# A change to a kernel

A Trainium2 kernel in raw Bass. Each change is traced through the code before it is run; then its result is given, and at the end why.

## The inputs

The reference program's inputs, by name, type and shape:

~~~text
x: float32 [1, 256, 512]
ctx_512: float32 [1, 4096, 128]
L0_xattn_Wq: float32 [2048, 512]
L0_xattn_w_kc_q: float32 [16, 128, 384]
L0_xattn_w_kc_kv: float32 [16, 128, 128]
L0_xattn_W_qr: float32 [16, 384, 64]
L0_xattn_W_kr: float32 [16, 128, 64]
L0_xattn_Wo: float32 [512, 2048]
L0_attn_ln_w: float32 [512]
L0_attn_ln_b: float32 [512]
L0_attn_W_in: float32 [512, 1536]
L0_attn_W_out: float32 [512, 512]
L0_ffn_w1: float32 [1408, 512]
L0_ffn_w2: float32 [512, 1408]
L0_ffn_w3: float32 [1408, 512]
~~~

## The kernel

This version passes the check below. Parts that the changes do not touch are left out, as marked.

~~~python
import concourse.bass as bass
from concourse import mybir
from contextlib import ExitStack
TOK = 256
TT = TOK // 128
DM = 512
DK = DM // 128
KEYS = 4096
DC = 128
XH = 16
HK = 128
DCQ = 384
# ... lines 13 to 20 left out
FC = FF // 128
EPS = 1e-5
# ... lines 23 to 35 stand in the diff
    HPARTS = ((0, 6 * 128), (6 * 128, FF))
    ASCALE = float(DH) ** -0.5
    ctx = ExitStack()
    with ctx:
        A = 16512
        B = A + 64 * KB
        C = B + 32 * KB
        D = C + 32 * KB
        EF = D + 32 * KB
        G = EF + 28 * KB
        def at(name, offset, shape, dt=f32):
            return nc.alloc_sbuf_tensor_at(name, shape, dt, offset=offset)
# ... lines 48 to 52 left out
        stage = at("stage", A + 36 * KB, [128, 2, 4, 512])
        qrope = at("qrope", A + 52 * KB, [128, 2, QC * TOK])
        qrot = at("qrot", A + 58 * KB, [128, 2, QC * TOK])
        wqr_sb = at("wqr_sb", EF, [128, 2, XH // 2 * QC, 2 * RR])
        qrT = at("qrT", EF + 24 * KB, [128, 2, TOK])
        qhk = at("qhk", D + 16 * KB, [128, XH, TOK])
        wq_hi = [at(f"wq_hi{k}", o, [128, DK, 2 * HK], f32r) for k, o in enumerate((B + 28 * KB, C + 12 * KB))]
# ... lines 60 to 74 stand in the diff
        wo_lo = at("wo_lo", B, [128, XH, DM], f32r)
        wo_hi = at("wo_hi", A, [128, XH, DM], f32r)
        winq_sb = at("winq_sb", C, [128, DK, DM])
        wink_sb = at("wink_sb", C + 8 * KB, [128, DK, DM])
        winv_sb = at("winv_sb", EF, [128, DK, DM])
        wout_sb = at("wout_sb", D, [128, FG, DM])
        h1 = at("h1", A + 54 * KB, [128, TT, DM])
# ... lines 82 to 102 left out
        def small(name, shape, dt=f32):
            size = 4 if dt == f32 or dt == f32r else 2
            for n in shape[1:]:
                size *= n
            t = at(name, off[0], shape, dt)
            off[0] += (size + 31) // 32 * 32
            return t
        x_sb = small("x_sb", [128, TT, DM])
        shared = off[0]
        hTn = small("hTn", [128, DK, TOK])
        hT_hi = at("hT_hi", shared, [128, DK, TOK], f32r)
        qcur = at("qcur", shared, [128, 2, 2, TOK], f32r)
        ident = small("ident", [128, 128])
# ... lines 116 to 123 stand in the diff
        qsin_sb = at("qsin_sb", tables + 3 * KB, [128, QC * TOK])
        rot_tmp = at("rot_tmp", tables, [128, 512])
        z0 = at("z0", C + 28 * KB, [128, TT, DM])
        st = small("st", [128, TT, 6])
        mv = small("mv", [128, TT, 2])
        ve = small("ve", [128, TT])
        sd = small("sd", [128, TT])
        eps = small("eps", [128, 1])
        rs = small("rs", [128, TT])
        nt = small("nt", [128, TT])
# ... lines 134 to 141 stand in the diff
        az = small("az", [128, 8, HPG])
        arz = small("arz", [128, 8, HPG])
        wpart = small("wpart", [128, 3, 4])
        wtot = small("wtot", [128, 3])
        wmean = small("wmean", [128, 3])
        wscale = small("wscale", [128, 3])
        hmax = small("hmax", [128, TT, 3])
# ... lines 149 to 157 left out
        def bank(n, a=0, b=512):
            return ps[:, n * 512 + a:n * 512 + b]
        def sem(name):
            return ctx.enter_context(nc.semaphore(name))
# ... lines 162 to 164 left out
        ao_done = sem("ao_done")
# ... lines 166 to 173 stand in the diff
        const_step = sem("const_step")
        ctxc_done = sem("ctxc_done")
        ctxl_hi_done = sem("ctxl_hi_done")
# ... lines 177 to 183 stand in the diff
        final_done = sem("final_done")
# ... lines 185 to 194 left out
        hi_done = sem("hi_done")
# ... lines 196 to 199 left out
        kh_done = sem("kh_done")
        kl_done = sem("kl_done")
        kmul_done = sem("kmul_done")
# ... lines 203 to 212 stand in the diff
        qcur_done = sem("qcur_done")
# ... lines 214 to 220 left out
        ql_done = sem("ql_done")
# ... lines 222 to 224 left out
        qrot_done = sem("qrot_done")
# ... lines 226 to 228 left out
        rz_done = sem("rz_done")
# ... lines 230 to 236 left out
        vh_done = sem("vh_done")
        vl_done = sem("vl_done")
        vt_done = sem("vt_done")
# ... lines 240 to 266 left out
        zsum_done = sem("zsum_done")
        kbd_done = [sem(f"kbd_done{k}") for k in range(2)]
# ... lines 269 to 289 stand in the diff
            return w[:, 2 * q // WQG % 2, :, first:first + 2 * HK]
        def score_bank(s):
            return 2 - s // 2 % 2 * 2
        def last_turn(i):
            return isinstance(i, int) and i == XH // 2
        def k_rows(copy, t, a):
            part = slice(a * DH, (a + 1) * DH)
# ... lines 297 to 299 left out
        def _(sp):
# ... lines 301 to 307 left out
                sp.dma_start(wkcq_sb[:, g % 2], wkcq[:, g * WQG:(g + 1) * WQG, :]).then_inc(wkcq_in[g], 16)
# ... lines 309 to 315 stand in the diff
                sp.dma_start(s[0:64, 1], ctxT[64:128, blk]).then_inc(ctx_in[n % 2], 16)
# ... lines 317 to 319 left out
            def load_wqr(k):
                part = slice(k * XH // 4 * QC, (k + 1) * XH // 4 * QC)
# ... lines 322 to 344 left out
            for n in range(4, NCH):
# ... lines 346 to 348 left out
            sp.dma_start(lnp[:, 0], ln_w).then_inc(lnp_in, 16)
# ... lines 350 to 360 stand in the diff
            sp.dma_start(winv_sb[:, :, :], w_v).then_inc(win_in, 16)
# ... lines 362 to 371 left out
        def _(pool):
            nc.gpsimd.memset(ident[:, :], 0.0).then_inc(const_step, 1)
# ... lines 374 to 378 left out
            nc.gpsimd.memset(ones[:, :], 1.0).then_inc(const_done, 1)
# ... lines 380 to 382 left out
            def query_sum(h):
                if 0 <= h < XH:
                    pool.wait_ge(qrot_done, 5 * (h + 1))
                    nc.gpsimd.tensor_tensor(qrope[:, h % 2], qrope[:, h % 2], qrot[:, h % 2],
                                            ALU.add).then_inc(qrope_done, 1)
            for p in range(STEPS):
                if p == 3:
                    query_sum(p - 2)
                if p % 2 == 1 and 0 <= (p - 3) // 2 < NCH:
# ... lines 392 to 394 left out
                    nc.gpsimd.tensor_tensor(s[:, 0], s[:, 0], s[:, 2], ALU.mult).then_inc(kmul_done, 1)
                    nc.gpsimd.tensor_tensor(s[:, 1], s[:, 1], s[:, 3], ALU.mult).then_inc(kmul_done, 1)
                if p != 3:
                    query_sum(p - 2)
            def head_queries(h, par):
                wait(pool, scores_done, 8 * (h - 1))
# ... lines 401 to 405 left out
            pool.wait_ge(ql_done, 1)
            head_queries(1, 1)
            pool.wait_ge(ql_done, XH // 2)
# ... lines 409 to 411 left out
            pool.wait_ge(av_done, 16 * XH)
# ... lines 413 to 415 left out
            for t in range(TT):
                pool.wait_ge(z_done, TT + 2 * t + 1)
                nc.gpsimd.tensor_tensor(x_sb[:, t, :], x_sb[:, t, :], h1[:, t, :], ALU.add).then_inc(x2_done, 1)
# ... lines 419 to 422 left out
            def weight_round(j, wf, wb):
                pool.wait_ge(wmagic_done, j + 1)
                nc.gpsimd.tensor_scalar(wb[:, :], wf[:, :], -MAGIC, 1.0, ALU.add, ALU.mult).then_inc(wround_done, 1)
# ... lines 426 to 439 left out
        def _(pe):
            def transposes(dst, src, n, idn=ident):
                for c in range(n):
                    last = nc.tensor.transpose(dst[:, c * 128:(c + 1) * 128], src[:, c * 128:(c + 1) * 128], idn[:, :])
                return last
# ... lines 445 to 450 left out
            def keep_busy(n, b):
                for _ in range(n):
# ... lines 453 to 456 left out
            def value_product(n):
# ... lines 458 to 464 stand in the diff
                                            ctx_c[:, 2 * n + a, :], start=True, stop=True)
                last.then_inc(ctxl_ps, 1)
            def output_product(t, h):
# ... lines 468 to 470 left out
                tok = slice(t * 128, (t + 1) * 128)
                nc.tensor.matmul(bank(2 + t), ctxl_hi[:, h, tok], wo_hi[:, h, :], start=(h == 0), stop=False)
                nc.tensor.matmul(bank(2 + t), ctxl_hi[:, h, tok], wo_lo[:, h, :], start=False, stop=False)
# ... lines 474 to 480 stand in the diff
                    if j == 0 and r % 2 == 0:
# ... lines 482 to 485 left out
                    if first_turn and r == 0:
                        pe.wait_ge(kh_done, j + 1)
                        pe.wait_ge(kl_done, j + 1)
                    if first_turn and s == 0:
# ... lines 490 to 496 stand in the diff
                    q = [qcur[:, r // 2, x, r % 2 * 128:r % 2 * 128 + 128] for x in range(2)]
                    key = slice(j * 512, (j + 1) * 512)
                    nc.tensor.matmul(o, q[0], KH[:, key], start=True, stop=False)
                    nc.tensor.matmul(o, q[0], KL[:, key], start=False, stop=False)
# ... lines 501 to 543 stand in the diff
                    output_product(0, PRODUCT_STEPS.index(s))
            pe.wait_ge(z_done, TT)
            token_transposes(z0, 0, zT_done)
            for p in range(STEPS):
                if p % 2 == 0 and p < XH:
                    q = p // 2
                    wait(pe, qhk_copied, q)
# ... lines 551 to 553 left out
                    for a in range(2):
                        head = slice(a * HK, (a + 1) * HK)
                        for c in range(DK):
# ... lines 557 to 559 left out
                            hi, lo = wq_hi[q % 2][:, c, head], wq_pair(wq_lo, q)[:, c, head]
# ... lines 561 to 565 left out
                if 0 <= h < XH:
# ... lines 567 to 569 left out
                    wait(pe, qrot_done, 5 * (h - 1))
# ... lines 571 to 579 left out
                if 0 <= h < XH:
# ... lines 581 to 583 left out
                    if h % 2 == 0:
                        wait(pe, qr_copied, h // 2)
# ... lines 586 to 591 left out
                if n >= 0 and n % 2 == 0 and n < XH:
# ... lines 593 to 595 left out
                    wait(pe, ql_done, n // 2)
# ... lines 597 to 599 left out
                    last.then_inc(qabs_done, 1)
# ... lines 601 to 617 stand in the diff
                        value_product(XH // 2 - 1)
                    output_product(t, h)
            def tile_transposes(src, b, count, idn=ident):
                transposes(bank(b), src, DK).then_inc(count, 1)
            def weight_sum(j, dst):
                pe.wait_ge(wtot_done, j + 1)
                nc.tensor.matmul(dst, ones[:, :], wtot[:, j:j + 1], start=True, stop=True).then_inc(wsum_done, 1)
# ... lines 625 to 654 left out
            def head_scores(u):
# ... lines 656 to 662 left out
                wait(pe, aexp_done, 4 * (u - 1))
# ... lines 664 to 670 left out
            def head_transposes(g, a):
                pe.wait_ge(prob_done, 4 * (2 * g + 1) + a + 1)
                wait(pe, pT_done[a % 2], 2 * g + a // 2)
# ... lines 674 to 679 left out
            def head_product(g, a):
                if a == 0:
                    wait(pe, cT_done, g - 1)
# ... lines 683 to 771 left out
        def _(act):
# ... lines 773 to 778 left out
            def query_weight_high(q):
                act.wait_ge(wq_in[2 * q // WQG], 16)
                wait(act, qhk_done, q - 1)
                nc.scalar.activation(wq_hi[q % 2][:, :, :], wq_pair(wq_sb, q), ACT.Copy).then_inc(wq_hi_done, 1)
# ... lines 783 to 788 left out
            for p in range(STEPS):
                if p % 2 == 1 and p + 3 < XH:
                    query_weight_high((p + 3) // 2)
                if p % 2 == 0 and p < XH:
                    act.wait_ge(qhk_done, p // 2 + 1)
                    nc.scalar.activation(qhk[:, p:p + 2, :].rearrange("p h t -> p (h t)"), bank(0), ACT.Copy)\
                        .then_inc(qhk_copied, 1)
                if p == XH - 1:
                    act.wait_ge(qhk_done, XH // 2)
                    act.wait_ge(ql_done, 1)
                    for x, q in enumerate((QH, QL)):
                        nc.scalar.activation(qcur[:, 0, x], q[:, 0, :], ACT.Copy).then_inc(qcur_first, 1)
# ... lines 801 to 807 stand in the diff
                    wait(act, qabs_done, n // 2 - 1)
                    nc.scalar.activation(qrT[:, n // 2 % 2, :], bank(6, 0, TOK), ACT.Copy).then_inc(qr_copied, 1)
                n = p - 6
                if n >= 0 and n % 2 == 0 and n < XH:
# ... lines 812 to 821 stand in the diff
                    .then_inc(ctxl_hi_done, 1)
            def output_weight_high(h):
# ... lines 824 to 861 stand in the diff
                output_weight_high(h)
            def scale_shift(t):
                act.wait_ge(zT_done, 2 + t)
                act.wait_ge(lnp_in, 64)
                for c in range(DK):
                    nc.scalar.activation(hTn[:, c, t * 128:(t + 1) * 128], bank(t, c * 128, (c + 1) * 128), ACT.Identity,
                                         bias=lnp[:, 1, c:c + 1], scale=lnp[:, 0, c:c + 1]).then_inc(hTn_done, 1)
            def abs_sum(j, c):
# ... lines 870 to 872 left out
                wait(act, junk_done, 4 * j + c)
                n = wf.shape[1] // 4
                nc.scalar.activation(junk[:, 0:n], wf[:, c * n:(c + 1) * n], ACT.Abs,
                                     accum_out=wpart[:, j, c:c + 1]).then_inc(junk_done, 1)
            def natural_copy(t, j):
                act.wait_ge(qkv_done, 3 * t + j + 1)
                nc.scalar.activation(qkn[:, t, j, :], bank(QKV_BANK[t][j]), ACT.Copy).then_inc(qkn_done, 1)
# ... lines 880 to 905 left out
            nc.scalar.activation(warm[:, 1:2], ones[:, 0:1], ACT.Exp).then_inc(warm_done, 1)
            abs_sum(1, 3)
            def exponentials(u, first=0, end=HPG):
# ... lines 909 to 911 left out
                for a in range(first, end):
                    nc.scalar.activation(prob[:, u % 4, a, :], bank(4 + u % 2 * 2 + a // 2, a % 2 * TOK, (a % 2 + 1) * TOK),
                                         ACT.Exp, bias=anb[:, u, a:a + 1], scale=ASCALE,
                                         accum_out=az[:, u, a:a + 1]).then_inc(aexp_done, 1)
            def probabilities_out(g, a):
                act.wait_ge(apT_done, 4 * g + a + 1)
                wait(act, aav_done, 4 * (g - 1) + a + 1)
                nc.scalar.activation(pT[:, a].rearrange("p k t -> p (k t)"), bank(1), ACT.Copy).then_inc(pT_done[1], 1)
# ... lines 920 to 941 left out
            for t in range(TT):
# ... lines 943 to 945 left out
                if t == 0:
                    act.wait_ge(h2T_ps, 2)
                    nc.scalar.activation(h2T[:, 1, :], bank(7).bitcast(bf16)[:, 0:DM], ACT.Copy).then_inc(h2T_done, 1)
            for t in range(TT):
                for k, (a, b) in enumerate(HPARTS):
                    act.wait_ge(hT_ps, 2 * t + k + 1)
                    nc.scalar.activation(hT[:, t, a:b], bank(6 + k).bitcast(bf16)[:, 0:b - a], ACT.Copy).then_inc(hT_done, 1)
        @block.vector
        def _(dve):
            chain = [0]
            def link(ins):
                chain[0] += 1
                ins.then_inc(dve_chain, 1)
                dve.wait_ge(dve_chain, chain[0])
            roots, variances = [0], [0]
            def layernorm(src, dst, first=0, end=TT, in_psum=None, copied=None):
# ... lines 962 to 971 left out
                nc.vector.tensor_scalar(ve[:, tiles], mv[:, tiles, 1], EPS, None, ALU.add).then_inc(dve_chain, 1)
# ... lines 973 to 976 left out
                for t in range(first, end):
                    nc.vector.scalar_tensor_tensor(out=nt[:, t:t + 1], in0=rs[:, t:t + 1], scalar=ve[:, t:t + 1],
                                                   in1=rs[:, t:t + 1], op0=ALU.mult, op1=ALU.mult).then_inc(dve_chain, 1)
# ... lines 980 to 983 left out
                for t in range(first, end):
                    if copied is not None:
                        dve.wait_ge(copied, t + 1)
                    nc.vector.tensor_scalar(dst[:, t, :], src[:, t, :], mv[:, t, 0:1], rs[:, t:t + 1],
                                            ALU.subtract, ALU.mult).then_inc(z_done, 1)
# ... lines 989 to 992 left out
            def query_weight_low(q):
                dve.wait_ge(wq_hi_done, q + 1)
                nc.vector.tensor_tensor(wq_pair(wq_lo, q), wq_pair(wq_sb, q), wq_hi[q % 2][:, :, :].bitcast(f32),
                                        ALU.subtract).then_inc(wq_lo_done, 1)
            query_weight_low(0)
            for b in range(2):
                dve.wait_ge(hT_hi_done, b + 1)
                chunks = slice(2 * b, 2 * b + 2)
                nc.vector.tensor_tensor(hT_lo[:, chunks, :].rearrange("p c t -> p (c t)"), bank(b),
                                        hT_hi[:, chunks, :].rearrange("p c t -> p (c t)").bitcast(f32),
                                        ALU.subtract).then_inc(hT_lo_done, 1)
            def context_low(n):
                dve.wait_ge(ctxl_hi_done, n + 1)
                pair = slice(2 * n, 2 * n + 2)
                nc.vector.tensor_tensor(ctxl_lo[:, pair, :].rearrange("p h t -> p (h t)"), bank(n % 2),
                                        ctxl_hi[:, pair, :].rearrange("p h t -> p (h t)").bitcast(f32),
                                        ALU.subtract).then_inc(ctxl_lo_done, 1)
            def output_weight_low(h):
# ... lines 1011 to 1025 stand in the diff
                    dve.wait_ge(scores_done, n + 1)
                    if isinstance(i, int) and i == 0:
                        if s == 1:
                            dve.wait_ge(qhk_done, XH // 2)
# ... lines 1030 to 1037 stand in the diff
                    if c == 3:
# ... lines 1039 to 1058 stand in the diff
                    output_weight_low(SPLIT_STEPS.index(s))
            for p in range(STEPS):
# ... lines 1061 to 1063 left out
                if 0 <= h < XH:
# ... lines 1065 to 1067 left out
                    wait(dve, qr_done, h - 1)
                    o = (2 + h % 2 * 2) * 512
                    nc.vector.tensor_tensor(qrope[:, h % 2], ps[:, o:o + QC * TOK], qcos_sb[:, :], ALU.mult)\
                        .then_inc(qrot_done, 1)
                    for a, b in ((0, 1), (1, 0)):
                        nc.vector.tensor_tensor(qrot[:, h % 2, a * TOK:(a + 1) * TOK], ps[:, o + b * TOK:o + (b + 1) * TOK],
                                                qsin_sb[:, a * TOK:(a + 1) * TOK], ALU.mult).then_inc(qrot_done, 1)
                    for a, b in ((0, 64), (64, 0)):
                        nc.vector.tensor_tensor(qrot[a:a + 64, h % 2, 2 * TOK:], ps[b:b + 64, o + 2 * TOK:o + 3 * TOK],
                                                qsin_sb[b:b + 64, 2 * TOK:], ALU.mult).then_inc(qrot_done, 1)
                if p % 2 == 0 and 0 <= (p - 4) // 2 < NCH:
# ... lines 1079 to 1081 left out
                    nc.vector.tensor_tensor(s[:, 0], s[:, 0], s[:, 1], ALU.add).then_inc(kr_done, 1)
                    dve.wait_ge(kh_done, n + 1)
                    key = slice(n * 512, (n + 1) * 512)
                    nc.vector.tensor_tensor(KL[:, key], s[:, 0], KH[:, key].bitcast(f32), ALU.subtract).then_inc(kl_done, 1)
                if p in (XH + 2, XH + 3, XH + 4):
                    attention_step(0, 2 * (p - XH) - 3, True, False, False)
                n = p - 6
                if n >= 0 and n % 2 == 0 and n < XH:
                    dve.wait_ge(qh_done, n // 2 + 1)
# ... lines 1091 to 1105 stand in the diff
                output_weight_low(h)
            for t in range(TT):
                dve.wait_ge(xo_done, t + 1)
                nc.vector.tensor_tensor(x_sb[:, t, :], bank(2 + t), x_sb[:, t, :], ALU.add).then_inc(x1_done, 1)
# ... lines 1110 to 1113 left out
            def rotate(t, j):
                dve.wait_ge(qkn_done, 2 * t + j + 1)
                wait(dve, rot_done, 2 * t + j)
# ... lines 1117 to 1120 left out
                nc.vector.tensor_tensor(a, src, cos, ALU.mult).then_inc(dve_chain, 1)
                for e in range(2):
                    sin = acs[:, t, 1, e::2].unsqueeze(1).broadcast_to([128, AH, ROT // 2])
                    nc.vector.tensor_tensor(b[:, :, e::2], src[:, :, 1 - e::2], sin, ALU.mult).then_inc(dve_chain, 1)
                chain[0] += 3
                dve.wait_ge(dve_chain, chain[0])
                nc.vector.tensor_tensor(src, a, b, ALU.add).then_inc(rot_done, 1)
# ... lines 1128 to 1135 left out
            def weight_total(j):
                dve.wait_ge(junk_done, 4 * j + 4)
                nc.vector.tensor_reduce(wtot[:, j:j + 1], wpart[:, j, :], AX.X, ALU.add).then_inc(wtot_done, 1)
            def weight_scale(j, src):
# ... lines 1140 to 1143 left out
                nc.vector.reciprocal(wscale[:, j:j + 1], wmean[:, j:j + 1]).then_inc(wscale_done, 1)
# ... lines 1145 to 1158 left out
            def normalise(u):
                dve.wait_ge(aexp_done, 4 * (u + 1))
                link(nc.vector.reciprocal(arz[:, u, :], az[:, u, :]))
                for a in range(HPG):
                    nc.vector.tensor_scalar(prob[:, u % 4, a, :], prob[:, u % 4, a, :], arz[:, u, a:a + 1], None,
                                            ALU.mult).then_inc(prob_done, 1)
            def maxima(u):
# ... lines 1166 to 1169 left out
                nc.vector.tensor_scalar(anb[:, u, :], anm[:, u, :], ASCALE, None, ALU.mult).then_inc(anb_done, 1)
# ... lines 1171 to 1310 left out
~~~

## The check

Each version is built for the chip and then run in the instruction-level simulator with its race detector on. The run must end, and the outputs must be finite and agree with the reference within bounds. A version can fail by a data race, a semaphore race, a deadlock, NaN or inf, wrong values, a read of memory that it has not written, or a refusal by the build. The simulator fills memory that was never written with NaN and refuses most reads of bytes that still belong to an earlier tile. The race detector takes semaphore waits and drains, with what follows from them, as order. Queue order serves between TensorE's matmuls and transposes, except in the row-tile case below; on another engine it does not order a compute instruction's write after an earlier compute instruction's read, whatever the distance. It also counts as data races, when nothing orders them, two engines on one PSUM bank and 32-partition quadrant, reads included; two matmuls from different row tiles of one tiling mode into one bank and quadrant; and two Pool instructions in which different Q7 cores both read or both write the same 16 partitions, the cores being counted from each operand's start partition. A wait on an engine's compute instruction covers its earlier compute instructions. Most reads of SBUF or PSUM bytes last written under another tensor's name are refused, padding included.

## Change 1, to the kernel above

~~~diff
--- before.py
+++ after.py
@@ -23,13 +23,15 @@
 MAGIC = 12582912.0
 def program(nc, x_in, ctxT, kcos, ksin, qcos, qsin, wq, wkcq, wqr, wkr, wkv, wo,
             ln_w, ln_b, w_q, w_k, w_v, w_out, acos, asin, w1, w2, w3, out):
-    f32, f32r, bf16 = mybir.dt.float32, mybir.dt.float32r, mybir.dt.bfloat16
+    f32, f32r, bf16, f16 = mybir.dt.float32, mybir.dt.float32r, mybir.dt.bfloat16, mybir.dt.float16
     ALU, ACT, AX = mybir.AluOpType, mybir.ActivationFunctionType, mybir.AxisListType
     KB = 1024
-    PTLAG, HILAG, AVLAG = 20, 21, 22
+    EXLAG, HILAG, LOLAG, AVLAG = 8, 16, 18, 24
+    VBLOCK = 16
+    VSCALE, PSCALE = 2.0 ** 15, 2.0 ** 15
     NCH = KEYS // 512
-    SPLIT_STEPS = (12, 14, 16, 17, 18, 19, 20)
-    PRODUCT_STEPS = (16, 18, 19, 20, 21)
+    SPLIT_STEPS = (12, 14, 16, 17, 18, 19, 20, 21, 22, 23)
+    PRODUCT_STEPS = (18, 19, 20, 21, 22, 23)
     EARLY = NCH
     STEPS = XH + 6
     QKV_BANK = ((4, 2, 3), (5, 6, 3))
@@ -60,15 +62,17 @@
         hT_lo = at("hT_lo", B + 12 * KB, [128, DK, TOK], f32r)
         KH = at("KH", B, [128, KEYS], f32r)
         KL = at("KL", B + 16 * KB, [128, KEYS], f32r)
-        VH = at("VH", C, [128, KEYS], f32r)
-        VL = at("VL", C + 16 * KB, [128, KEYS], f32r)
+        VH = at("VH", C, [128, KEYS], f16)
+        VL = at("VL", C + 8 * KB, [128, KEYS], f16)
+        split = at("split", C + 16 * KB, [128, 4, 8, 2, 128], f16)
+        absolute = at("absolute", C + 16 * KB, [128, 512])
         QH = at("QH", D, [128, XH, TOK], f32r)
         QL = at("QL", D + 16 * KB, [128, XH, TOK], f32r)
         rows = at("rows", A, [128, 4, KEYS])
-        pt_hi = at("pt_hi", EF, [128, 4, 512], f32r)
-        pt_lo = at("pt_lo", EF + 8 * KB, [128, 4, 512], f32r)
+        pT16 = at("pT16", EF, [128, 4, 8, 2, 128], f16)
         wkv_sb = at("wkv_sb", EF + 16 * KB, [128, XH, HK])
         ctx_c = at("ctx_c", D, [128, XH, TOK])
+        ctx_rows = ctx_c[:, :, :].rearrange("p h (t q) -> p (h t) q", t=TT)
         ctxl_lo = at("ctxl_lo", D, [128, XH, TOK], f32r)
         ctxl_hi = at("ctxl_hi", D + 16 * KB, [128, XH, TOK], f32r)
         wo_sb = at("wo_sb", B, [128, XH, DM])
@@ -116,8 +120,8 @@
         ones = small("ones", [128, 128])
         identb = small("identb", [128, 128], bf16)
         tables = off[0]
-        diag = small("diag", [128, TOK])
-        bc_sb = small("bc_sb", [128, TOK])
+        diag = small("diag", [128, 128], f32r)
+        acc_lo = small("acc_lo", [128, 2, 128])
         cT = small("cT", [128, FG, TOK])
         junk = small("junk", [128, FF], bf16)
         qcos_sb = at("qcos_sb", tables, [128, QC * TOK])
@@ -134,8 +138,13 @@
         mx = small("mx", [128, 4, 4])
         negm = small("negm", [128, 4])
         zpart = small("zpart", [128, 4, 4])
-        zsum = small("zsum", [128, 2])
-        rz = small("rz", [128, 2])
+        zsum = small("zsum", [128, 4])
+        rz = small("rz", [128, 4])
+        vpart = small("vpart", [128, NCH])
+        vsum = small("vsum", [128, 1])
+        vinv = small("vinv", [128, 1])
+        vscale = small("vscale", [128, 1], f32r)
+        unscale = small("unscale", [128, 1])
         lnp = small("lnp", [128, 2, DK])
         anm = small("anm", [128, 8, HPG])
         anb = small("anb", [128, 8, HPG])
@@ -166,8 +175,7 @@
         apT_done = sem("apT_done")
         ascore_done = sem("ascore_done")
         av_done = sem("av_done")
-        bc_copied = sem("bc_copied")
-        bc_done = sem("bc_done")
+        acc_copied = sem("acc_copied")
         bd_zero = sem("bd_zero")
         cT_done = sem("cT_done")
         const_done = sem("const_done")
@@ -177,7 +185,6 @@
         ctxl_lo_done = sem("ctxl_lo_done")
         ctxl_ps = sem("ctxl_ps")
         cw_done = sem("cw_done")
-        diag_done = sem("diag_done")
         down_done = sem("down_done")
         dve_chain = sem("dve_chain")
         exp_done = sem("exp_done")
@@ -203,10 +210,11 @@
         kr_done = sem("kr_done")
         lnp_in = sem("lnp_in")
         lo_done = sem("lo_done")
+        vabs_done = sem("vabs_done")
+        vscale_done = sem("vscale_done")
         negm_done = sem("negm_done")
         pads_zero = sem("pads_zero")
         prob_done = sem("prob_done")
-        pt_done = sem("pt_done")
         qT_done = sem("qT_done")
         qabs_done = sem("qabs_done")
         qbig_done = sem("qbig_done")
@@ -269,21 +277,20 @@
         ctx_in = [sem(f"ctx_in{k}") for k in range(2)]
         wo_in = [sem(f"wo_in{k}") for k in range(4)]
         pT_done = [sem(f"pT_done{k}") for k in range(2)]
+        pt_in = [sem(f"pt_in{k}") for k in range(4)]
         wkcq_in = [sem(f"wkcq_in{k}") for k in range(XH // WQG)]
         wqr_in = [sem(f"wqr_in{k}") for k in range(2)]
         wq_in = [sem(f"wq_in{k}") for k in range(XH // WQG)]
-        def v_bank(n):
-            return bank(4 if n == NCH - 1 else 1)
         def wait(eng, sem, value):
             if not isinstance(value, int) or value > 0:
                 eng.wait_ge(sem, value)
-        def attention_loop(eng, step, first, second, third, start=0):
+        def attention_loop(eng, step, first, second, third, end, start=0):
             for s in range(start, 32):
                 step(0, s, s >= first, s >= second, s >= third)
             with eng.Fori(1, XH // 2) as i:
                 for s in range(32):
                     step(i, s, True, True, True)
-            for s in range(max(first, second, third % 32)):
+            for s in range(end):
                 step(XH // 2, s, s < first, s < second, third == 32 or s < third)
         def wq_pair(w, q):
             first = 2 * q % WQG * HK
@@ -309,7 +316,6 @@
             def load_ctx(n):
                 if n >= 2:
                     sp.wait_ge(kl_done, n - 1)
-                    sp.wait_ge(vt_done, n - 1)
                 blk = slice(n * 512, (n + 1) * 512)
                 s = stage[:, n % 2]
                 sp.dma_start(s[:, 0], ctxT[:, blk]).then_inc(ctx_in[n % 2], 16)
@@ -350,11 +356,23 @@
             sp.dma_start(lnp[:, 1], ln_b).then_inc(lnp_in, 16)
             sp.dma_start(acs[:, :, 0], acos).then_inc(lnp_in, 16)
             sp.dma_start(acs[:, :, 1], asin).then_inc(lnp_in, 16)
+            def turn_probabilities(i, rows_of_turn):
+                for r in rows_of_turn:
+                    for c in range(4):
+                        sp.wait_ge(lo_done, 16 * i + 4 * r + c + 1)
+                        if r > 0 or not isinstance(i, int) or i > 0:
+                            sp.wait_ge(av_done, 32 * i + 8 * (r - 1) + 2 * c + 2)
+                        sp.dma_start_transpose(pT16[:, c].rearrange("p b x q -> p (b x) q"),
+                                               split[:, c].rearrange("p b x k -> p (b x k)")).then_inc(pt_in[c], 16)
+            turn_probabilities(0, range(4))
+            with sp.Fori(1, XH // 2 - 1) as i:
+                turn_probabilities(i, range(4))
+            turn_probabilities(XH // 2 - 1, range(2))
             sp.wait_ge(scores_done, 8 * XH)
             for k in range(4):
                 heads = slice(k * XH // 4, (k + 1) * XH // 4)
                 sp.dma_start(wo_sb[:, heads, :], wo[:, heads, :]).then_inc(wo_in[k], 16)
-            sp.wait_ge(pt_done, 16 * XH)
+            turn_probabilities(XH // 2 - 1, range(2, 4))
             sp.wait_ge(av_done, 16 * XH)
             sp.dma_start(wink_sb[:, :, :], w_k).then_inc(win_in, 16)
             sp.dma_start(winq_sb[:, :, :], w_q).then_inc(win_in, 16)
@@ -458,7 +476,7 @@
                 if n == 0:
                     pe.wait_ge(wkv_in, 16)
                     pe.wait_ge(row_copied, 8 * XH)
-                pe.wait_ge(ctxc_done, 2 * n + 2)
+                pe.wait_ge(ctxc_done, 4 * n + 4)
                 wait(pe, ctxl_lo_done, n - 1)
                 for a in range(2):
                     last = nc.tensor.matmul(bank(n % 2, a * TOK, (a + 1) * TOK), wkv_sb[:, 2 * n + a, :],
@@ -474,7 +492,7 @@
                 last = nc.tensor.matmul(bank(2 + t), ctxl_lo[:, h, tok], wo_hi[:, h, :], start=False, stop=(h == XH - 1))
                 if h == XH - 1:
                     last.then_inc(xo_done, 1)
-            def attention_step(i, s, scores, batch, product):
+            def attention_step(i, s, scores, product, _):
                 if scores:
                     r, j = s // 8, s % 8
                     first_turn = isinstance(i, int) and i == 0
@@ -490,7 +508,6 @@
                         pe.wait_ge(qrot_done, 5 * (XH - 1))
                     if first_turn and s == 2:
                         pe.wait_ge(qhk_copied, XH // 2)
-                        pe.wait_ge(vl_done, NCH - 1)
                     if j % 2 == 0:
                         wait(pe, row_copied, 16 * i + s // 2 - 1)
                     o = bank(score_bank(s) + j % 2)
@@ -501,43 +518,35 @@
                     last = nc.tensor.matmul(o, q[1], KH[:, key], start=False, stop=True)
                     if j % 2 == 1:
                         last.then_inc(scores_done, 1)
+                if isinstance(i, int) and i == 0 and 0 <= s - VBLOCK < NCH:
+                    n = s - VBLOCK
+                    if n == 0:
+                        pe.wait_ge(qrot_done, 5 * XH)
+                        pe.wait_ge(vscale_done, 1)
+                    wait(pe, vl_done, n - 1)
+                    for k in range(4):
+                        key = slice(n * 512 + k * 128, n * 512 + (k + 1) * 128)
+                        o = bank(4 + n % 2, k * 128, (k + 1) * 128)
+                        nc.tensor.matmul(o, KH[:, key], diag[:, :], start=True, stop=False)
+                        last = nc.tensor.matmul(o, KL[:, key], diag[:, :], start=False, stop=True)
+                    last.then_inc(vt_done, 1)
                 if product:
-                    if isinstance(i, int) and 32 * i + s == AVLAG:
-                        pe.wait_ge(vh_done, NCH)
-                        pe.wait_ge(ql_done, XH // 2)
-                    b = (s - AVLAG) % 16
-                    par = (s - AVLAG) // 16 % 2
-                    B0 = 32 * i + s - AVLAG
-                    pe.wait_ge(lo_done, B0 + 1)
-                    for k in range(2):
-                        v = slice((2 * b + k) * 128, (2 * b + k + 1) * 128)
-                        hi, lo = (x[:, (s - AVLAG) % 4, k * TOK:(k + 1) * TOK] for x in (pt_hi, pt_lo))
-                        acc = bank(6 + par, 0, TOK)
-                        nc.tensor.matmul(acc, VH[:, v], hi, start=(b == 0 and k == 0), stop=False)
-                        nc.tensor.matmul(acc, VH[:, v], lo, start=False, stop=False)
-                        last = nc.tensor.matmul(acc, VL[:, v], hi, start=False, stop=(b == 15 and k == 1))
+                    r, b = (s - AVLAG) // 8, (s - AVLAG) % 8
+                    if isinstance(i, int) and i == 0:
+                        pe.wait_ge(vl_done, b + 1)
+                        if b == 0:
+                            pe.wait_ge(ql_done, XH // 2)
+                    if b == 0:
+                        wait(pe, ctxc_done, 4 * i + r - 1)
+                    if b % 2 == 0:
+                        pe.wait_ge(pt_in[b // 2], 16 * (4 * i + r) + 16)
+                    for k in range(4):
+                        v = slice((4 * b + k) * 128, (4 * b + k + 1) * 128)
+                        p = pT16[:, b // 2, b % 2 * 4 + k]
+                        nc.tensor.matmul(bank(6 + r % 2, 0, 128), VL[:, v], p[:, 0, :], start=(b == 0 and k == 0), stop=False)
+                        last = nc.tensor.matmul(bank(6 + r % 2, 0, 256), VH[:, v], p.rearrange("p x q -> p (x q)"),
+                                                start=False, stop=(b == 7 and k == 3))
                     last.then_inc(av_done, 1)
-                    if b == 15:
-                        pe.wait_ge(diag_done, 2 * (2 * i + (s - AVLAG) // 16) + 2)
-                        nc.tensor.matmul(bank(6 + par, TOK, 2 * TOK), ones[:, :], diag[:, :],
-                                         start=True, stop=True).then_inc(bc_done, 1)
-                if batch:
-                    if isinstance(i, int) and 32 * i + s == PTLAG:
-                        pe.wait_ge(vl_done, NCH)
-                        pe.wait_ge(qrot_done, 5 * XH)
-                    b = (s - PTLAG) % 16
-                    head = 2 * i + (s - PTLAG) // 16
-                    par = (s - PTLAG) // 16 % 2
-                    wait(pe, lo_done, 32 * i + s - PTLAG - 1)
-                    if b % 4 == 0:
-                        pe.wait_ge(exp_done, 8 * head + 4 + b // 4 + 1)
-                    for k in range(2):
-                        for t in range(TT):
-                            key = (2 * b + k) * 128
-                            o = (k * TT + t) * 128
-                            last = nc.tensor.transpose(bank(4 + (s - PTLAG) % 2, o, o + 128),
-                                                       rows[:, 2 * par + t, key:key + 128], ident[:, :])
-                    last.then_inc(pt_done, 1)
                 if last_turn(i) and s % 2 == 0 and 2 <= s < XH:
                     value_product(s // 2 - 1)
                 if last_turn(i) and s in PRODUCT_STEPS:
@@ -601,17 +610,9 @@
                 if p == XH + 1:
                     attention_step(0, 0, True, False, False)
                     attention_step(0, 1, True, False, False)
-                if p % 2 == 1 and 0 <= (p - 5) // 2 < NCH:
-                    n = (p - 5) // 2
-                    pe.wait_ge(kr_done, n + 1)
-                    if n == NCH - 1:
-                        pe.wait_ge(qrot_done, 5 * XH)
-                    else:
-                        wait(pe, vl_done, n)
-                    transposes(v_bank(n), stage[:, n % 2, 0], 4).then_inc(vt_done, 1)
             attention_step(0, 6, True, False, False)
             attention_step(0, 7, True, False, False)
-            attention_loop(pe, attention_step, 0, PTLAG, AVLAG, EARLY)
+            attention_loop(pe, attention_step, 0, AVLAG, AVLAG, AVLAG, EARLY)
             for t in range(TT):
                 for h in range(len(PRODUCT_STEPS) if t == 0 else 0, XH):
                     if t == 0 and h == XH // 2:
@@ -801,7 +802,11 @@
                 if p % 2 == 0 and 0 <= (p - 4) // 2 < NCH:
                     n = (p - 4) // 2
                     act.wait_ge(kr_done, n + 1)
-                    nc.scalar.activation(KH[:, n * 512:(n + 1) * 512], stage[:, n % 2, 0], ACT.Copy).then_inc(kh_done, 1)
+                    key = slice(n * 512, (n + 1) * 512)
+                    nc.scalar.activation(KH[:, key], stage[:, n % 2, 0], ACT.Copy).then_inc(kh_done, 1)
+                    act.wait_ge(kh_done, n + 1)
+                    nc.scalar.activation(absolute[:, :], KH[:, key].bitcast(f32), ACT.Abs, accum_out=vpart[:, n:n + 1])\
+                        .then_inc(vabs_done, 1)
                 n = p - 5
                 if n >= 0 and n % 2 == 0 and n < XH:
                     act.wait_ge(qr_done, n + 2)
@@ -812,10 +817,6 @@
                     act.wait_ge(qabs_done, n // 2 + 1)
                     nc.scalar.activation(QH[:, n:n + 2, :].rearrange("p h t -> p (h t)"), bank(7), ACT.Copy)\
                         .then_inc(qh_done, 1)
-                if p % 2 == 1 and 0 <= (p - 5) // 2 < NCH:
-                    n = (p - 5) // 2
-                    act.wait_ge(vt_done, n + 1)
-                    nc.scalar.activation(VH[:, n * 512:(n + 1) * 512], v_bank(n), ACT.Copy).then_inc(vh_done, 1)
             def context_high(n):
                 act.wait_ge(ctxl_ps, n + 1)
                 nc.scalar.activation(ctxl_hi[:, 2 * n:2 * n + 2, :].rearrange("p h t -> p (h t)"), bank(n % 2), ACT.Copy)\
@@ -824,38 +825,41 @@
                 if h % 4 == 0:
                     act.wait_ge(wo_in[h // 4], 16)
                 if h == 0:
-                    act.wait_ge(pt_done, 16 * (XH - 1))
+                    act.wait_ge(lo_done, 8 * (XH - 1))
                 nc.scalar.activation(wo_hi[:, h, :], wo_sb[:, h, :], ACT.Copy).then_inc(wo_hi_done, 1)
-            def attention_step(i, s, exps, batch, product):
-                if batch:
-                    B0 = 32 * i + s - HILAG
-                    act.wait_ge(pt_done, B0 + 1)
-                    wait(act, av_done, B0 - 3)
-                    nc.scalar.activation(pt_hi[:, (s - HILAG) % 4, :], bank(4 + (s - HILAG) % 2), ACT.Copy)\
-                        .then_inc(hi_done, 1)
-                    b, par = (s - HILAG) % 16, (s - HILAG) // 16 % 2
-                    if b == 5 and product:
-                        head = 2 * i + (s - HILAG) // 16 - 1
-                        act.wait_ge(bc_done, head + 1)
-                        nc.scalar.activation(bc_sb[:, :], bank(6 + 1 - par, TOK, 2 * TOK), ACT.Copy).then_inc(bc_copied, 1)
+            def accumulator_copy(row, par):
+                act.wait_ge(av_done, 8 * row + 8)
+                nc.scalar.activation(acc_lo[:, par, :], bank(6 + par, 128, 256), ACT.Identity, scale=unscale[:, 0:1])\
+                    .then_inc(acc_copied, 1)
+            def attention_step(i, s, exps, highs, product):
+                if isinstance(i, int) and i == 0 and 0 <= s - VBLOCK < NCH:
+                    n = s - VBLOCK
+                    act.wait_ge(vt_done, n + 1)
+                    nc.scalar.activation(VH[:, n * 512:(n + 1) * 512], bank(4 + n % 2), ACT.Copy).then_inc(vh_done, 1)
+                if s % 8 == 0 and product:
+                    r = (s - 32) // 8
+                    accumulator_copy(4 * i + r, r % 2)
                 if s % 2 == 1 and exps:
-                    r, c = s // 8 - 1, s % 8 // 2
-                    row = 4 * i + r
+                    r, c = (s - EXLAG) // 8, s % 8 // 2
                     if c == 0:
-                        act.wait_ge(negm_done, row + 1)
-                        if r % 2 == 0:
-                            wait(act, diag_done, row - 2)
+                        act.wait_ge(negm_done, 4 * i + r + 1)
                     chunk = rows[:, r % 4, c * 1024:(c + 1) * 1024]
                     nc.scalar.activation(chunk, chunk, ACT.Exp, bias=negm[:, r % 4:r % 4 + 1],
                                          accum_out=zpart[:, r % 4, c:c + 1]).then_inc(exp_done, 1)
+                if s % 2 == 1 and highs:
+                    r, c = (s - HILAG) // 8, s % 8 // 2
+                    row = 4 * i + r
+                    if c == 0:
+                        act.wait_ge(rz_done, row + 1)
+                    wait(act, pt_in[c], 16 * row)
+                    nc.scalar.activation(split[:, c, :, 0, :], rows[:, r % 4, c * 1024:(c + 1) * 1024].rearrange(
+                        "p (b k) -> p b k", k=128), ACT.Identity, scale=rz[:, r % 4:r % 4 + 1]).then_inc(hi_done, 1)
                 if last_turn(i) and s % 2 == 1 and 3 <= s < XH + 1:
                     context_high(s // 2 - 1)
                 if last_turn(i) and s in SPLIT_STEPS:
                     output_weight_high(SPLIT_STEPS.index(s))
-            attention_loop(act, attention_step, 8, HILAG, 32)
-            act.wait_ge(bc_done, XH)
-            act.wait_ge(ctxc_done, XH - 1)
-            nc.scalar.activation(bc_sb[:, :], bank(7, TOK, 2 * TOK), ACT.Copy).then_inc(bc_copied, 1)
+            attention_loop(act, attention_step, EXLAG, HILAG, 32, AVLAG)
+            accumulator_copy(2 * XH - 1, 1)
             for h in range(len(SPLIT_STEPS), XH):
                 if h == 13:
                     context_high(XH // 2 - 1)
@@ -1011,15 +1015,51 @@
                 dve.wait_ge(wo_hi_done, h + 1)
                 nc.vector.tensor_tensor(wo_lo[:, h, :], wo_sb[:, h, :], wo_hi[:, h, :].bitcast(f32),
                                         ALU.subtract).then_inc(wo_lo_done, 1)
-            def attention_step(i, s, scores, batch, product):
-                if batch:
-                    B0 = 32 * i + s - HILAG
-                    b, par = (s - HILAG) % 16, (s - HILAG) // 16 % 2
-                    head = 2 * i + (s - HILAG) // 16
-                    slot = (s - HILAG) % 4
-                    dve.wait_ge(hi_done, B0 + 1)
-                    nc.vector.tensor_tensor(pt_lo[:, slot, :], bank(4 + (s - HILAG) % 2), pt_hi[:, slot, :].bitcast(f32),
-                                            ALU.subtract).then_inc(lo_done, 1)
+            def context_row(row, par):
+                dve.wait_ge(acc_copied, row + 1)
+                nc.vector.scalar_tensor_tensor(out=ctx_rows[:, bass.ds(row, 1), :].rearrange("p a q -> p (a q)"),
+                                               in0=bank(6 + par, 0, 128), scalar=unscale[:, 0:1], in1=acc_lo[:, par, :],
+                                               op0=ALU.mult, op1=ALU.add).then_inc(ctxc_done, 1)
+            def row_scale(row, par):
+                dve.wait_ge(exp_done, 4 * row + 4)
+                nc.vector.tensor_reduce(zsum[:, par:par + 1], zpart[:, par, :], AX.X, ALU.add).then_inc(zsum_done, 1)
+                dve.wait_ge(zsum_done, 2 * row + 1)
+                nc.vector.tensor_scalar(zsum[:, par:par + 1], zsum[:, par:par + 1], 1.0 / PSCALE, None, ALU.mult)\
+                    .then_inc(zsum_done, 1)
+                dve.wait_ge(zsum_done, 2 * row + 2)
+                nc.vector.reciprocal(rz[:, par:par + 1], zsum[:, par:par + 1]).then_inc(rz_done, 1)
+            def value_scale():
+                dve.wait_ge(vabs_done, NCH)
+                link(nc.vector.tensor_reduce(vsum[:, :], vpart[:, :], AX.X, ALU.add))
+                link(nc.vector.tensor_scalar(vsum[:, :], vsum[:, :], 1e-30, 1.0 / VSCALE, ALU.max, ALU.mult))
+                link(nc.vector.reciprocal(vscale[:, :], vsum[:, :]))
+                nc.vector.tensor_scalar(diag[:, :], ident[:, :], vscale[:, 0:1].bitcast(f32), None, ALU.mult)\
+                    .then_inc(vscale_done, 1)
+                link(nc.vector.reciprocal(vinv[:, :], vscale[:, :].bitcast(f32)))
+                nc.vector.tensor_scalar(unscale[:, :], vinv[:, :], 1.0 / PSCALE, None, ALU.mult).then_inc(vscale_done, 1)
+            def attention_step(i, s, scores, lows, product):
+                if isinstance(i, int) and i == 0:
+                    if s == VBLOCK - 2:
+                        value_scale()
+                    if 0 <= s - VBLOCK < NCH:
+                        n = s - VBLOCK
+                        dve.wait_ge(vh_done, n + 1)
+                        key = slice(n * 512, (n + 1) * 512)
+                        nc.vector.tensor_tensor(VL[:, key], bank(4 + n % 2), VH[:, key], ALU.subtract).then_inc(vl_done, 1)
+                if s % 8 == 0 and product:
+                    r = (s - 32) // 8
+                    context_row(4 * i + r, r % 2)
+                begun = not isinstance(i, int) or (s >= HILAG if i == 0 else s < HILAG)
+                if s % 8 == 0 and begun:
+                    r = (s - HILAG) // 8
+                    row_scale(4 * i + r, r % 4)
+                if s % 2 == 1 and lows:
+                    r, c = (s - LOLAG) // 8, (s - LOLAG) % 8 // 2
+                    dve.wait_ge(hi_done, 16 * i + 4 * r + c + 1)
+                    nc.vector.scalar_tensor_tensor(out=split[:, c, :, 1, :],
+                                                   in0=rows[:, r % 4, c * 1024:(c + 1) * 1024].rearrange("p (b k) -> p b k", k=128),
+                                                   scalar=rz[:, r % 4:r % 4 + 1], in1=split[:, c, :, 0, :],
+                                                   op0=ALU.mult, op1=ALU.subtract).then_inc(lo_done, 1)
                 if s % 2 == 1 and scores:
                     r, c = s // 8, s % 8 // 2
                     n = 16 * i + s // 2
@@ -1030,8 +1070,7 @@
                         if s == 9:
                             dve.wait_ge(qabs_done, XH // 2)
                         if s == 17:
-                            dve.wait_ge(vt_done, NCH)
-                    wait(dve, pt_done, 32 * i - 32 + r // 2 * 16 + 4 * c + 4)
+                            dve.wait_ge(kl_done, NCH)
                     nc.vector.tensor_scalar(rows[:, r, c * 1024:(c + 1) * 1024],
                                             ps[:, score_bank(s) * 512:(score_bank(s) + 2) * 512], 1.0, None, ALU.mult, ALU.max,
                                             accum_out=mx[:, r, c:c + 1]).then_inc(row_copied, 1)
@@ -1039,20 +1078,6 @@
                         dve.wait_ge(row_copied, n + 1)
                         nc.vector.tensor_reduce(negm[:, r:r + 1], mx[:, r, :], AX.X, ALU.max, negate=True)\
                             .then_inc(negm_done, 1)
-                if batch and b == 6 and product:
-                    dve.wait_ge(bc_copied, head)
-                    nc.vector.tensor_tensor(ctx_c[:, bass.ds(head - 1, 1), :].rearrange("p a t -> p (a t)"),
-                                            bank(6 + 1 - par, 0, TOK), bc_sb[:, :], ALU.mult).then_inc(ctxc_done, 1)
-                if batch and b == 13:
-                    dve.wait_ge(exp_done, 8 * head + 8)
-                    nc.vector.tensor_reduce(zsum[:, :], zpart[:, 2 * par:2 * par + 2, :], AX.X, ALU.add)\
-                        .then_inc(zsum_done, 1)
-                    dve.wait_ge(zsum_done, head + 1)
-                    nc.vector.reciprocal(rz[:, :], zsum[:, :]).then_inc(rz_done, 1)
-                    dve.wait_ge(rz_done, head + 1)
-                    for t in range(TT):
-                        nc.vector.tensor_scalar(diag[:, t * 128:(t + 1) * 128], ident[:, :], rz[:, t:t + 1], None,
-                                                ALU.mult).then_inc(diag_done, 1)
                 if last_turn(i) and s % 2 == 1 and 3 <= s < XH + 1:
                     context_low(s // 2 - 1)
                 if last_turn(i) and s in SPLIT_STEPS:
@@ -1091,15 +1116,9 @@
                     nc.vector.tensor_tensor(QL[:, n:n + 2, :].rearrange("p h t -> p (h t)"), bank(7),
                                             QH[:, n:n + 2, :].rearrange("p h t -> p (h t)").bitcast(f32), ALU.subtract)\
                         .then_inc(ql_done, 1)
-                if p % 2 == 1 and 0 <= (p - 5) // 2 < NCH:
-                    n = (p - 5) // 2
-                    dve.wait_ge(vh_done, n + 1)
-                    key = slice(n * 512, (n + 1) * 512)
-                    nc.vector.tensor_tensor(VL[:, key], v_bank(n), VH[:, key].bitcast(f32), ALU.subtract).then_inc(vl_done, 1)
             attention_step(0, 7, True, False, False)
-            attention_loop(dve, attention_step, 0, HILAG, 32, EARLY)
-            dve.wait_ge(bc_copied, XH)
-            nc.vector.tensor_tensor(ctx_c[:, XH - 1, :], bank(7, 0, TOK), bc_sb[:, :], ALU.mult).then_inc(ctxc_done, 1)
+            attention_loop(dve, attention_step, 0, LOLAG, 32, AVLAG, EARLY)
+            context_row(2 * XH - 1, 1)
             for h in range(len(SPLIT_STEPS), XH):
                 if h == 13:
                     context_low(XH // 2 - 1)
~~~

### Trace

1. The diff in order.
- Lags: EXLAG 8, HILAG 16, LOLAG 18, AVLAG 24, VBLOCK 16. Split steps grow to 10, product steps to 6.
- Buffers: VH and VL become f16 at C and C+8K. `split` (16 KB) and `absolute` (2 KB) sit at C+16K, and `pT16` (16 KB) at EF. `ctx_rows` is a view of `ctx_c`.
- Smalls: `diag` is 512 B and `acc_lo` 1 KB. zsum and rz widen; vpart, vsum, vinv, vscale and unscale are added.
- Semaphores: bc_*, diag_done and pt_done go; acc_copied, vabs_done, vscale_done and pt_in[4] come.
- SP: DMA transposes of `split` into `pT16`; load_ctx loses its vt_done wait.
- PE: V blocks in banks 4/5 at s=16..23, AV per row in banks 6/7. The probability transposes are removed.
- ACT: abs sums, VH copies, highs, accumulator copies.
- DVE: value_scale, row_scale, lows, context_row.

2. Space. `pT16` is 4*8*2*128*2 = 16384 B, ending where `wkv_sb` starts (EF+16K). `split` ends at C+32K. diag+acc_lo is 1536 B against 2048 before, and the other smalls add under 300 B, so the small area shrinks. `rot_tmp` (2 KB at `tables`) now covers the first 512 B of `cT`. Does a rotation overwrite cT? cT needs products of both token tiles' probabilities, hence all rotations; its own write comes later.

3. `absolute` at p=4. It overlaps what was VL chunk 0, written at p=5. The tiles of lines 48-52 are left out, so their places cannot be checked. Successive abs writes are separated by ACT's own `kh_done` wait. The first high waits `rz_done`, which follows exp_done increments queued later on ACT, so the last abs is covered.

4. Stage and rows. Removing the PE transposes leaves Pool, ACT and DVE as readers of stage, all before kl_done. The row 2 write at s=17 waits `kl_done, NCH`.

5. value_scale at s=14 runs once (DVE loop starts at 8). It waits vabs_done 8; the last abs is at p=18. `diag` overwrites qcos_sb, last read by DVE itself: the preceding `link` waits cover earlier DVE reads. vscale = 2^15/sum|v|, so |V| scaled is at most 32768, below f16's limit. `unscale` is read by ACT after a wait on a later rz_done, and by DVE after its own later zsum_done waits.

6. V blocks. Key block as stationary times diagonal gives [key, d] with d scaled. PE n=0 waits qrot_done 80, freeing banks 4/5; n>=2 waits vl_done n-1, which follows ACT's read through vh_done. VL and VH overwrite wq_hi[1] at C+12K after qhk_done, waited at s=1.

7. One row traced, row 0. Copies occur at s=1,3,5,7, exps at 9..15, row_scale at 16 (`exp_done` 4), highs at 17..23, lows at 19..25, products at 24..31. The high reads ACT's own exps: rz_done closes it. zsum: reduce, wait 1, scale, wait 2, reciprocal. The scaled probability is at most 32768 in f16.

8. Reuse of rows: is DVE's next copy (s=33) ordered after its own low read (s=19)? It waits scores_done 17; PE waited row_copied 15, a DVE increment at s=29, which covers s=19. zpart reuse: exp of row R+4 waits negm_done R+5, later on DVE than row_scale(R). negm is rewritten after lows that waited for highs. rz is rewritten after the zsum self-waits.

9. Split and pT16. The high of row R waits `pt_in[c]` at 16R, so the transpose of row R-1 has landed. The low follows hi_done. SP waits lo_done 4R+c+1 and av_done 8(R-1)+2c+2, exactly the two products reading that chunk. Can two DMAs share pt_in[c] in flight? No: the av_done wait implies PE saw the earlier full 16(R) count. All the new transposes are on SP, one stream.

10. Operand layout. `split[:, c]` is [q, 2048] and the destination [k, 16, q], f16, 128 partitions, base 16512 = 516*32, so 32-byte aligned. Product b,k uses block (b//2)*8 + b%2*4 + k = 4b+k, matching VH and VL.

11. PSUM flags. The VL matmul with start clears the whole bank's bits and writes columns 0:128. VH without start then adds at 0:128 and overwrites at 128:256, where bits are clear; later ones accumulate. The Trainium skill states this zero region for 2 KiB per quadrant. Result: hi*VL + hi*VH in one half, lo*VH in the other, summed by context_row with unscale = 1/(vscale*2^15). VECTOR takes one PSUM input there, bank 6+par; acc_lo is SBUF.

12. Accumulator reuse. Row R at b=0 waits ctxc_done R-1, meaning rows up to R-2 are out; i=1,s=0 gives 0. That also frees acc_lo[par], read by context_row. Bank 7 first use waits ql_done 8, and the ACT reads precede it. The bank 6 read by qr_copied precedes qh_done on ACT.

13. ctx_rows row R is D+512R, QH's own head and half. The scores of that row needed the qcur copy, so the old bytes are consumed. value_product(n) needs 4n+4 rows; n=6 at s=14 needs 28, ready in turn 7.

14. Last turn. ACT: exps s<8 give row 31, highs s<16 give rows 30 and 31. DVE: lows s<18 give row 29 c3 at s=1 through row 31 c3 at s=17; row_scale gives 30 at s=0 and 31 at s=8. PE: products s<24 give rows 29, 30, 31. context_row gives 28, 29, 30, then 31 after the loop.
 Does SP hang on `scores_done, 8*XH` before rows 30 and 31? PE in turn 7 needs pt_in only up to row 28, and SP has issued 28; its row 29 c3 waits lo_done 120 from DVE s=1, which needs no later SP work. Row 31 products at s=16 need ctxc_done 30 (DVE s=8, av_done 240 from PE s=7). No cycle.

15. Output weights. wo_sb over KH and KL follows scores_done 128. wo_hi covers A..A+32K, rows slots 0 and 1; lo_done 120 means rows 0..29 are finished, and slots 2 and 3 lie above. The w_k, w_q and w_v loads wait av_done 256 = 8*32, which implies the transposes and lows.

16. Arguments. PE gets (0, 24, 24, end 24, start 8), ACT (8, 16, 32, 24), DVE (0, 18, 32, 24, start 8): each first-turn threshold complements its last-turn one. ACT.Abs already runs without a bias operand, so Identity without one follows the same form.

17. Weighing. No printed line gives a failure. The riskiest new access is the SP transpose of `split` while ACT and DVE refill it; `wait(act, pt_in[c], 16 * row)` with hi_done closes it. Remaining doubt lies in the omitted tile placements near C+16K and in builder acceptance of the 2048-wide SBUF transpose. The forecast is a pass.

Verdict before the run: it passes the check (chance of passing: 77 in 100).

### Result

The version was refused by the build.

~~~text
ValueError: Not accumulating in float32! This might be a precision bug. Fix or silence `with nc.allow_low_precision(reason=...):`
  line 1120, in _: attention_loop(dve, attention_step, 0, LOLAG, 32, AVLAG, EARLY)
  line 289, in attention_loop: step(0, s, s >= first, s >= second, s >= third)
  line 1043, in attention_step: value_scale()
  line 1035, in value_scale: link(nc.vector.reciprocal(vscale[:, :], vsum[:, :]))
~~~

## Trying a fix

The message names line 1035 in `value_scale`, reached through lines 1120, 289 and 1043: `reciprocal(vscale[:, :], vsum[:, :])`. Its output `vscale` was declared by the change as `small("vscale", [128, 1], f32r)`, and the build refuses this reciprocal because its output is not float32. `vsum`, `vinv`, `zsum`, `rz` and `unscale` are f32, so the other new reductions and reciprocals do not repeat the slip. Making `vscale` f32 would lose its rounding before both uses: `diag` is f32r, while `unscale` must invert the factor that `diag` really carries. A repair has to take the reciprocal in f32 and round it afterwards. `vinv` is free until its own reciprocal, so it can hold the f32 result, and a linked multiply by 1.0 can write `vscale`.

~~~diff
--- before.py
+++ after.py
@@ -1033,5 +1033,6 @@
                 link(nc.vector.tensor_reduce(vsum[:, :], vpart[:, :], AX.X, ALU.add))
                 link(nc.vector.tensor_scalar(vsum[:, :], vsum[:, :], 1e-30, 1.0 / VSCALE, ALU.max, ALU.mult))
-                link(nc.vector.reciprocal(vscale[:, :], vsum[:, :]))
+                link(nc.vector.reciprocal(vinv[:, :], vsum[:, :]))
+                link(nc.vector.tensor_scalar(vscale[:, :], vinv[:, :], 1.0, None, ALU.mult))
                 nc.vector.tensor_scalar(diag[:, :], ident[:, :], vscale[:, 0:1].bitcast(f32), None, ALU.mult)\
                     .then_inc(vscale_done, 1)
~~~

Every reciprocal then writes f32, and `vscale` keeps its f32r rounding through an elementwise multiply of the form that `diag` uses. Both instructions are linked, so the read of `vinv` ends before its later rewrite; the chain gains one count and no space is added. The build stopped early, so later faults may be hidden: acceptance of the SBUF transpose, the omitted placements near `absolute`, and the new waits remain untested. These weigh more than the patch. Chance of passing: 66 in 100.

The patched version stopped with an error in the simulator.

~~~text
RuntimeError: I-1211: start=False matmul into ps accumulates into some of its elements and overwrites others (their has_written bits differ): an earlier matmul of the group wrote a different footprint
~~~

### A second try, on top of the first

The first fault is gone: the build now completes, and a second fault that it hid shows in the simulator. The message names matmul I-1211 into `ps`, without a source line; its wording fits the PE product lines that the change added. At b == 0 and k == 0 the `VL` matmul with start=True clears the bank's bits, then sets those of columns 0:128. The next one, `VH` over 0:256 with start=False, finds 128 columns set and 128 clear, so it would add to one half and overwrite the other. Trace step 11 relied on that mixture, which the check refuses. The group has to open with its widest footprint. Putting `VH` first there does so; all other products keep their order, so the last matmul still spans 256 columns with stop.

~~~diff
--- before.py
+++ after.py
@@ -544,7 +544,11 @@
                         v = slice((4 * b + k) * 128, (4 * b + k + 1) * 128)
                         p = pT16[:, b // 2, b % 2 * 4 + k]
-                        nc.tensor.matmul(bank(6 + r % 2, 0, 128), VL[:, v], p[:, 0, :], start=(b == 0 and k == 0), stop=False)
-                        last = nc.tensor.matmul(bank(6 + r % 2, 0, 256), VH[:, v], p.rearrange("p x q -> p (x q)"),
-                                                start=False, stop=(b == 7 and k == 3))
+                        opening = b == 0 and k == 0
+                        for high in ((True, False) if opening else (False, True)):
+                            if high:
+                                last = nc.tensor.matmul(bank(6 + r % 2, 0, 256), VH[:, v], p.rearrange("p x q -> p (x q)"),
+                                                        start=opening, stop=(b == 7 and k == 3))
+                            else:
+                                nc.tensor.matmul(bank(6 + r % 2, 0, 128), VL[:, v], p[:, 0, :], start=False, stop=False)
                     last.then_inc(av_done, 1)
                 if last_turn(i) and s % 2 == 0 and 2 <= s < XH:
~~~

The opening `VH` matmul sets the bits of all 256 columns, so every later `VL` and `VH` matmul of the row accumulates uniformly. Both halves receive the same products, no wait or count moves, and `av_done` still rides on the fourth `VH`. The run has reached the first product, so the build and the early transposes of `split` were accepted. Races in the turn loop, the last turn and the final values remain untested, which keeps the chance below certainty. Chance of passing: 80 in 100.

The patched version passed the check.

The pass confirms both patches together; the second was not run without the first, and the patched version was not run on a chip. They remove the two refusals: the reciprocal writes f32 and rounding to float32r is a separate step, and each row's group opens over all 256 columns. The second patch only satisfies the simulator's check: it reorders the first two products of a row, whose sums the old order would also have formed by the written-bit rule. The tries call each repair necessary, which is too strong. The build's message also offers `nc.allow_low_precision`, and the first `VH` product could instead have been split at column 128, one matmul for each half. They give up no overlap by a wait between engines and no part of the change; `value_scale` gains one linked instruction.

## Why change 1 failed

Two rules decide the case. The first comes from the build's message: this `reciprocal` may not write an output other than float32 unless `nc.allow_low_precision` is given. Float32r output alone is not what is refused. `tensor_tensor` with `ALU.subtract` writes the f32r tensor `KL` in the passing kernel, and the patched version still writes `vscale` and `diag`, both f32r, with `tensor_scalar`. Printed reciprocals such as those into `rz` and `arz` write f32. In the patched version `unscale` is still derived from the rounded `vscale`, so scaling and unscaling match.

The second comes from the simulator: in accumulation groups issued as these are, a matmul with start=False may not add to some of its elements and overwrite others. Before the change, all three products of a step wrote `bank(6 + par, 0, TOK)`, so every matmul of a group had the footprint of the first. The Trainium skill's page "PSUM — Partial Sum Buffer" says that the chip decides this element by element, so by that page the mixture would give the intended sums. The refusal is the check's.

The trace in hindsight. Step 5 went wrong. It worked through `value_scale` for waits and f16 range, "vscale = 2^15/sum|v|", but never set each output's dtype beside its instruction.

The declaration `vscale = small("vscale", [128, 1], f32r)` beside `nc.vector.reciprocal(vscale[:, :], vsum[:, :])` was enough to raise the question. The check's description names only "a refusal by the build" and not this rule, so the code could raise the question but not settle it. The printed reciprocals that already passed, such as those into `wscale` and `arz`, write tensors of the default f32, so none vouched for an f32r output.

Step 11 described the written-bits as the Trainium skill does, and saw that `VH` adds in one half and overwrites in the other. It did not ask whether the simulator takes both in one matmul. The printed groups of the old products gave no example of it, which made this a doubt to name.

Step 17 placed the builder doubt on the transpose of `split` instead, which the patched version passes unchanged. Its sentence "No printed line gives a failure" is false for the `reciprocal` and for the first `VH` product.

Step 6 has a smaller slip: it says `VH` and `VL` overwrite `wq_hi[1]` at C + 12 KB. `VH` is 8 KB at C and ends before it; only `VL`, C + 8 KB to C + 16 KB, covers it. The semaphore counts of steps 9, 12 and 14 recount correctly, and the patched version passes with them.

To carry over. When a change adds a `reciprocal` whose output tensor is not float32, check the output dtype against the builder's float32 accumulation check. An accepted float32r output of `tensor_tensor` does not show that `reciprocal` may write one. When matmuls of different widths share an accumulation group, check that no matmul with start=False covers both elements already written in the group and elements not yet written. Opening the group with a matmul that covers every column is one way to keep this.
